# A change to a kernel

A Trainium2 kernel in raw Bass. Each change is traced through the code before it is run; then its result is given, and at the end why.

## The inputs

From the reference program:

~~~python
kernel_name = 'mk_recurrent_d1_jaxref_r4_1ce301'
~~~

The reference program's inputs, by name, type and shape:

~~~text
L0_attn_x: float32 [2, 2048, 256]
L0_attn_W_qkv: float32 [768, 256]
L0_attn_W_proj: float32 [256, 256]
L0_attn_b_proj: float32 [256]
L0_attn_ln_gamma: float32 [256]
L0_attn_ln_beta: float32 [256]
L0_attn_spatial_centers: float32 [256, 2]
L0_ffn_wqkv: float32 [2, 256, 1536]
L0_ffn_q_scale: float32 [2, 64]
L0_ffn_k_scale: float32 [2, 64]
L0_ffn_wo: float32 [2, 512, 256]
L0_ffn_ln_g: float32 [2, 256]
L0_ffn_ln_b: float32 [2, 256]
L0_ffn_w1: float32 [2, 256, 1364]
L0_ffn_b1: float32 [2, 1364]
L0_ffn_w2: float32 [2, 682, 256]
L0_ffn_b2: float32 [2, 256]
~~~

## The kernel

This version passes the check below. Parts that the changes do not touch are left out, as marked.

~~~python
from contextlib import ExitStack
import numpy as np
import concourse.bass as bass
from concourse import mybir
ACT = mybir.ActivationFunctionType
ALU = mybir.AluOpType
AX = mybir.AxisListType
F32 = mybir.dt.float32
F32R = mybir.dt.float32r
BF16 = mybir.dt.bfloat16
I32 = mybir.dt.int32
B, N, D = 2, 2048, 256
NT = N // 128
H, HD = 16, 16
# ... lines 15 to 17 left out
HT = 6
HREM = HID - 5 * 128
DEPTH = 2
# ... lines 21 to 23 left out
class Line:
    def __init__(self, sem):
        self.new_sem, self.ops, self.sem = sem, [], None
    def phase(self, name):
        self.before = self.last() if self.sem is not None else None
        self.sem, self.n = self.new_sem(name), 0
    def do(self, fn, *waits):
        self.n += 1
        self.ops.append((waits, fn, self.sem, 1))
        return (self.sem, self.n)
    def plain(self, fn):
        self.ops.append(((), fn, None, 0))
    def last(self):
        return (self.sem, self.n) if self.n else self.before
    def hold(self, *waits):
        self.ops.append((waits, None, None, 0))
    def branch(self, flag, *waits):
        self.ops.append((waits, flag, "branch", 0))
    def join(self, *waits):
        self.ops.append((waits, None, "join", 0))
    def emit(self, eng):
        seen = {}
        for waits, fn, sem, inc in self.ops:
            for w in waits:
                if w is not None and w[1] > seen.get(w[0], 0):
# ... lines 49 to 62 left out
class Queue(Line):
    def __init__(self):
        self.ops, self.landed = [], {}
    def load(self, sem, out, in_, *waits):
        self.landed[sem] = self.landed.get(sem, 0) + 16
        self.ops.append((waits, lambda e: e.dma_start(out, in_), sem, 16))
        return (sem, self.landed[sem])
def build(nc, i, out):
# ... lines 71 to 79 stand in the diff
    s_xsw = [[[sem(f"xsw{n}{b}{r}") for r in range(2)] for b in range(B)] for n in range(2 * DEPTH)]
    s_xs0 = sem("xs0")
    def phase(name, landed=None, waiting=None):
        before = [l.last() for l in lines] if pe.sem is not None else []
        before += sp.landed.items() if landed is None else landed
        for l in lines:
# ... lines 86 to 89 left out
    dr = lambda name, shape, dt=F32: nc.dram_tensor(name, shape, dt).ap()
    qk3 = dr("qk3", [2, 3, 256, B * N], BF16)
    mrow = dr("mrow", [3, B, H, N], BF16)
    mrow2 = dr("mrow2", [3, B, H, N], BF16)
    s_d = dr("s_d", [B * N, D])
    dmax_d = dr("dmax_d", [128])
    v_d = dr("v_d", [B, 128, NT * H * 17])
    eb_d = dr("eb_d", [128, 3 * 256])
    xs_d = [dr(f"xs{n}", [B, N + 1, 128]) for n in range(2 * DEPTH)]
    R = sb("R", [128, B, NT, D])
# ... lines 100 to 103 left out
    def tokens(ap, b, t, n):
        return ap[b * N + 128 * t:b * N + 128 * (t + n), :].rearrange("(j p) d -> p j d", p=128)
    xs_stored = {}
    def xs_store(n, b, t, count, wait):
        s = s_xsw[n][b][t // count % 2]
        l = sp.load(s, xs_d[n][b, 1 + 128 * t:1 + 128 * (t + count), :].rearrange("(j p) d -> p j d", p=128),
                    R[:, b, t:t + count, 128:256], wait, (s, sp.landed[s]) if s in sp.landed else None)
        for x in range(count):
# ... lines 112 to 116 left out
    def rsqrt_bits(r, v, tmp, *wait):
        d = dve.do(lambda e: e.tensor_scalar(r.bitcast(I32), v.bitcast(I32), 1, None, op0=ALU.logical_shift_right), *wait)
        d = dve.do(lambda e: e.tensor_scalar(r.bitcast(I32), r.bitcast(I32), -1.0, float(0x5F3759DF), op0=ALU.mult, op1=ALU.add), d)
        for _ in range(3):
            d = pool.do(lambda e: e.tensor_tensor(tmp, r, r, op=ALU.mult), d)
            d = pool.do(lambda e: e.tensor_tensor(tmp, tmp, v, op=ALU.mult), d)
            d = pool.do(lambda e: e.tensor_scalar(tmp, tmp, -0.5, 1.5, op0=ALU.mult, op1=ALU.add), d)
            d = pool.do(lambda e: e.tensor_tensor(r, r, tmp, op=ALU.mult), d)
        return d
    def rsqrt_start(r, v, tmp, wait):
        a = act.do(lambda e: e.activation(tmp, v, ACT.Ln, scale=65536.0), wait)
        return act.do(lambda e: e.activation(r, tmp, ACT.Exp, scale=-0.5, bias=eight[0:r.shape[0], :]), a, eight_set)
    def rsqrt_end(r, v, tmp, a):
        d = dve.do(lambda e: e.scalar_tensor_tensor(tmp, r, -0.5, r, op0=ALU.mult, op1=ALU.mult), a)
        d = dve.do(lambda e: e.tensor_tensor(tmp, tmp, v, op=ALU.mult), d)
        return dve.do(lambda e: e.scalar_tensor_tensor(r, tmp, 1.5, r, op0=ALU.add, op1=ALU.mult), d)
    def split(raw, hi, lo, wait, engine=None):
# ... lines 134 to 138 left out
    free = (nc.sbuf_base + 31) // 32 * 32
    class Area:
        def __init__(self, at, end):
            self.at, self.end = at, end
        def new(self, name, shape, dt=F32):
            t = nc.alloc_sbuf_tensor_at(name, shape, dt, offset=self.at)
            self.at += (int(np.prod(shape[1:])) * (2 if dt == BF16 else 4) + 31) // 32 * 32
            assert self.at <= self.end, name
            return t
        def skip(self, size):
            self.at += size
    room = Area(free, nc.sbuf_usable_end)
    QS0 = room.new("QS0", [128, 4, N], BF16)
    KS0 = room.new("KS0", [128, 4, N], BF16)
    at_v1 = room.at
    VB = [None, room.new("V1", [128, NT, H, 17])]
    at_begin = room.at
    VB[0] = room.new("V0", [128, NT, H, 17])
    SBs = [room.new("SBa", [128, 8, D])]
    room.skip(7680)
    at_small = room.at
    MX = room.new("MX", [16, 8])
    KM = room.new("KM", [128, B])
    ccol = room.new("ccol", [128, 3, 2])
    dm, dsc, dgt = (room.new(name, [128, 1]) for name in ("dm", "dsc", "dgt"))
    room.skip(64)
    EB = room.new("EB", [128, 3, 256])
    SBs.append(room.new("SBb", [128, 8, D]))
    at_oc = room.at
    OC = room.new("OC", [128, 2, 4, 512])
    at_second = room.at
# ... lines 170 to 176 stand in the diff
    gamB, betB, bpB = (room.new(name, [128, D]) for name in ("gamB", "betB", "bpB"))
    wp = room.new("wp", [128, 2, D])
    half = room.new("half", [128, 2])
    st2 = [room.new(f"st2{n}", [128, 6]) for n in range(2)]
    mv2 = room.new("mv2", [128, NT, 2])
    ve2, rs2, tm2 = (room.new(f"{name}2", [128, NT]) for name in ("ve", "rs", "tm"))
    at_lims = room.at
    lims = room.new("lims", [128, 2, 32])
    lim2 = room.new("lim2", [128, 2])
    limr = room.new("limr", [1, 2])
    chunks = (1, 2, 3, 0)
    def base_rows(t, n):
        c = chunks.index(t // 4)
        r = 4 * (c % 2) + t % 4
        return SBs[c // 2][:, r:r + n, :]
# ... lines 192 to 203 left out
    pb = Area(at_p, at_rest)
    XH = [pb.new(f"XH{n}", [128, 2, 512], F32R) for n in range(2)]
    XL = [pb.new(f"XL{n}", [128, 2, 512], F32R) for n in range(2)]
    onesb = pb.new("onesb", [128, 4, 128], F32R)
    SQ = [pb.new(f"SQ{n}", [128, 512], F32R) for n in range(2)]
# ... lines 209 to 218 left out
    s_mr = [sem(f"mr{b}") for b in range(B)]
# ... lines 220 to 225 left out
    for t in range(4):
        xl[0, t] = sp.load(sx[7 + t], R[:, 0, t:t + 1, :], tokens(i["x"], 0, t, 1))
    lw = sp.load(s_w, Wraw[:, :, :], i["wqkv_t"].rearrange("(k p) e -> p k e", p=128))
    lid = sp.load(s_c[0], ident[:, :], i["ident"])
    for c in range(1, 8):
        b, t = divmod(4 * c, NT)
        l = sp.load(sx[c - 1], R[:, b, t:t + 4, :], tokens(i["x"], b, t, 4))
# ... lines 233 to 238 left out
    for b in range(B):
# ... lines 240 to 242 left out
    for b in range(B):
        ns_set = pool.do(lambda e, b=b: e.memset(NS[b], 1.0))
    km_set = pool.do(lambda e: e.memset(KM[:, :], 1.0))
    for n in range(2 * DEPTH):
        for b in range(B):
            sp.load(s_xs0, xs_d[n][b, 0:1, :], zero[:, :], z1)
    for b in range(B):
# ... lines 250 to 255 left out
    def next_bank(use):
        uses.append(use)
        n = len(uses) - 1
        return bank(2 + n % 5), freed[uses[n - 5]] if n >= 5 else None
# ... lines 260 to 262 left out
    def ones_of_stack(n):
        done["kones0"] = pool.do(lambda e: e.memset(KS0[96:128, n, :], 1.0), pool.last())
# ... lines 265 to 286 left out
    def x_t(n):
        c, kf = divmod(n, 2)
# ... lines 289 to 294 left out
    def x_hi(n):
        c, kf = divmod(n, 2)
        done["x_hi", n] = act.do(lambda e: e.activation(XH[c % 2][:, kf, :], bank(kf), ACT.Copy),
                                 done["x_t", n], past("qk_mm", 4 * c - 5), past("v_mm", 2 * c - 3))
    def x_lo(n):
        c, kf = divmod(n, 2)
# ... lines 301 to 305 left out
        for n, (w, x, kf) in enumerate(((0, 0, 0), (0, 0, 1), (1, 0, 0), (1, 0, 1), (0, 1, 0), (0, 1, 1))):
# ... lines 307 to 309 left out
    def qk_mm(u):
        c, m = divmod(u, 4)
        X2 = (XH[c % 2], XL[c % 2])
        gb, free = next_bank(("qk", u))
# ... lines 314 to 339 left out
    def norm_mm(u):
        c, m = divmod(u, 4)
        done["norm_mm", u] = pe.do(lambda e: e.matmul(bank(7), onesb[:, m, :], SQ[u % 2][:, :], start=(m == 0), stop=(m == 3)),
                                   done["qk_sq", u], done["ones"], past("norm_max", c - 1))
    def norm_max(c):
        b, n = divmod(c, 4)
        dve.do(lambda e: e.tensor_scalar(NS[b][32 * n:32 * n + 16, :], bank(7)[0:16, :], 1e-9, 4e9, op0=ALU.max, op1=ALU.min),
               done["norm_mm", 4 * c + 3], ns_set)
        done["norm_max", c] = dve.do(lambda e: e.tensor_reduce(MX[:, c:c + 1], bank(7)[32:48, :], AX.X, ALU.max), done["norm_mm", 4 * c + 3])
    def v_mm(n):
        c, j2 = divmod(n, 2)
        X2 = (XH[c % 2], XL[c % 2])
        gb, free = next_bank(("v", n))
        held["v", n] = gb
        for jj in range(2):
            j = 2 * j2 + jj
            w = three(c, gb[:, 256 * jj:256 * jj + 256], 2, lambda w, x, kf: X2[x][:, kf, 128 * j:128 * j + 128],
                      lambda w, x, kf: W2[w][:, kf, 512:768], free)
# ... lines 358 to 365 left out
    def shift_scale(b):
        km = KM[:, b:b + 1]
        for n in range(4):
            d = dve.do(lambda e, n=n: e.tensor_reduce(KM[32 * n:32 * n + 16, b:b + 1], MX[:, 4 * b:4 * b + 4], AX.X, ALU.max),
# ... lines 370 to 372 left out
    def shift_root(b):
        a = act.do(lambda e: e.activation(NS[b], NS[b], ACT.Ln, scale=KM[:, b:b + 1]), done["shift_scale", b])
        done["shift_root", b] = act.do(lambda e: e.activation(NS[b], NS[b], ACT.Exp, scale=0.5), a)
# ... lines 376 to 379 left out
    def bias_stages():
# ... lines 381 to 384 left out
        def squares():
            d = pool.do(lambda e: e.tensor_tensor(flat(dx), flat(dx), flat(dx), op=ALU.mult), done["d"])
            d = pool.do(lambda e: e.tensor_tensor(flat(dy), flat(dy), flat(dy), op=ALU.mult), d)
            done["d"] = pool.do(lambda e: e.tensor_tensor(flat(dx), flat(dx), flat(dy), op=ALU.add), d)
# ... lines 389 to 392 left out
        def greatest():
            d = dve.do(lambda e: e.tensor_reduce(dm[:, :], flat(dx), AX.X, ALU.max), done["d"])
            l = sp.load(s_dm[0], dmax_d.rearrange("(p a) -> p a", a=1), dm[:, :], d)
            done["d"] = sp.load(s_dm[1], dmr, dmax_d.partition_broadcast(128), l)
        def scale():
            d = dve.do(lambda e: e.tensor_reduce(dm[:, :], dmr, AX.X, ALU.max), done["d"])
# ... lines 399 to 402 left out
        def bias():
            a = act.do(lambda e: e.activation(EB[:, :, :], dx, ACT.Exp, scale=dsc[:, :]), done["d"])
            done["bias"] = dve.do(lambda e: e.memset(EB[0:1, 0, :], 1.0), a)
        return [lambda j=j: differences(j) for j in range(3)] + [squares, roots, greatest, scale, bias]
    def stack_pieces(QS, KS, n, gi, shift, *waits):
        b, g = divmod(gi, 4)
        pieces = []
        for dst, part, s, w in ((QS, QPART, s_q[n], 0), (KS, KPART, s_k[n], 1)):
            for x in range(6):
                src = qk3[w, part[x], 64 * g:64 * g + 64, b * N:b * N + N].rearrange("(h d) n -> d h n", d=16)
                pieces.append(lambda dst=dst, x=x, s=s, src=src: sp.load(s, dst[16 * x:16 * x + 16, :, :], src, *waits))
        pieces.append(lambda: sp.load(s_q[n], QS[96:99, :, :], shift[:, b, 4 * g:4 * g + 4, :], *waits))
# ... lines 415 to 418 left out
    def first_stack(n):
        if n == 0:
            done["pieces"] = stack_pieces(QS0, KS0, 0, 0, mrow, *[done["stored", u] for u in range(12, 16)], done["shift_stored", 0], mz, done["kones0"])
# ... lines 422 to 428 left out
    once = [(w_split, -.5 + .01 * n, n) for n in range(2)] + [(w_split, .2, 2), (ones_round, .1, 0), (shift_scale, 4.3, 0), (shift_root, 4.46, 0), (shift, 4.62, 0)]
    once += [(ones_of_stack, 2.5 + .5 * n, n) for n in range(4)] + [(first_stack, 5.3 + .12 * n, n) for n in range(13)]
    second = {x_stats: -.06, x_rsqrt: .15, x_norm: .2}
    todo = [(second.get(stage, c + at[n]) if c == 1 else c + at[n], stage, len(at) * c + n)
            for stage, at in place for c in range(8) for n in range(len(at))]
    todo += [(at, stage, n) for stage, at, n in once]
# ... lines 435 to 441 stand in the diff
        known = {}
        if not first:
            pool.do(lambda e: e.memset(KS[0][96:128, :, :], 1.0))
        kones = pool.do(lambda e: e.memset(KS[1][96:128, :, :], 1.0))
        loads = {}
        s_free = [None] * 2
        def load_stacks(gi):
            n = gi % 2
            loads[gi] = load_stack(QS[n], KS[n], n, gi, shift, *waits(gi), s_free[n])
        if first:
            loads[0] = first
        else:
            load_stacks(0)
        sp.load(s_m, gamB[:, :], i["ln_gamma"].partition_broadcast(128))
        sp.load(s_m, betB[:, :], i["ln_beta"].partition_broadcast(128))
        sp.load(s_m, bpB[:, :], i["b_proj"].partition_broadcast(128))
        sp.load(s_m, half[:, :], i["half"])
# ... lines 459 to 468 stand in the diff
        beside = {}
        def later(k, fn):
            beside.setdefault(k, []).append(fn)
        def xn(b, t):
            return base_rows(t, 1)[:, 0, :] if again else R[:, b, t, :]
        def base_sums(t):
            b, t = divmod(t, NT)
            d = dve.do(lambda e: e.bn_stats(st2[t % 2][:, :], xn(b, t)), *base_waits)
            base_done["sums"] = dve.do(lambda e: e.bn_aggr(mv2[:, t, :], st2[t % 2][:, :]), d)
        def base_var(_):
            base_done["var"] = dve.do(lambda e: e.tensor_scalar(ve2[:, :], mv2[:, :, 1], LN_EPS, None, op0=ALU.add), base_done["sums"])
        def base_rsqrt(_):
            base_done["rsqrt"] = rsqrt_start(rs2[:, :], ve2[:, :], tm2[:, :], base_done["var"])
        def base_rsqrt_end(_):
            base_done["rsqrt"] = rsqrt_end(rs2[:, :], ve2[:, :], tm2[:, :], base_done["rsqrt"])
        def base(t):
            b, t = divmod(t, NT)
            v = base_rows(t, 1)[:, 0, :]
            d = dve.do(lambda e: e.tensor_scalar(v, xn(b, t), mv2[:, t, 0:1], rs2[:, t:t + 1], op0=ALU.subtract, op1=ALU.mult),
                       base_done["rsqrt"], stored.get(4 * (b - 1) + t // 4), *base_waits)
# ... lines 489 to 521 stand in the diff
            j = r % 16
            acc = 6 + k // 16 % 2
# ... lines 524 to 536 stand in the diff
        def divide(k, wait):
            gi, r = divmod(k, 64)
            b, g = divmod(gi, 4)
            c, m = chunks[r // 16], k // 16
            acc = 6 + m % 2
            odd = g % 2
            o = OC[:, g // 2, chunks.index(c), :]
            def sums():
                d = dve.do(lambda e: e.stream_shuffle(SH[:, :], bank(acc), [15 if odd else 16] * 32), wait, known.get("lims"))
                post["sums"] = dve.do(lambda e: e.tensor_scalar(SH[:, :], SH[:, :], 1e-30, None, op0=ALU.max), d)
            def least():
                dve.do(lambda e: e.tensor_reduce(lims[:, 0, m:m + 1], SH[:, :], AX.X, ALU.min), post["sums"])
            def greatest():
                known["lims"] = dve.do(lambda e: e.tensor_reduce(lims[:, 1, m:m + 1], SH[:, :], AX.X, ALU.max), post["sums"])
            def ratio(cols=slice(0, 512)):
                post["ratio"] = dve.do(lambda e: e.reciprocal(RC[:, cols], SH[:, cols]), post["sums"], post.get("end"))
            def scale():
                if not odd:
                    d = dve.do(lambda e: e.scalar_tensor_tensor(o, bank(acc), half[:, 0:1], RC[:, :], op0=ALU.mult, op1=ALU.mult),
                               post["ratio"], lm, oc_free.get(c))
# ... lines 557 to 563 stand in the diff
            at = (2, 3, 5, 6, 7, 8) if m < 30 else (1, 1, 2, 3, 5, 6)
            if m == 31:
                steps = [sums, lambda: ratio(slice(0, 256)), lambda: ratio(slice(256, 512)), *steps[2:]]
                at = (0, 1, 2, 3, 3, 8, 9)
            for x, fn in zip(at, steps):
# ... lines 569 to 592 stand in the diff
            if again:
                later(k0, lambda b=b: base_waits.extend(again(b, [stored.get(4 * (b - 1) + c) for c in range(4)])))
            for t in range(NT):
                later(k0 + t, lambda t=t, b=b: base_sums(NT * b + t))
                later(k0 + 22 + 2 * t, lambda t=t, b=b: base(NT * b + t))
            later(k0 + NT + 1, lambda: base_var(0))
            later(k0 + NT + 2, lambda: base_rsqrt(0))
            later(k0 + NT + 4, lambda: base_rsqrt_end(0))
# ... lines 601 to 610 stand in the diff
                fn()
        return step, known
    def sums_in_range(known, gb, *waits):
        for lim, op in ((0, ALU.min), (1, ALU.max)):
            d = dve.do(lambda e, lim=lim, op=op: e.tensor_reduce(lim2[:, lim:lim + 1], lims[:, lim, :], AX.X, op), known["lims"])
            w = pe.do(lambda e, lim=lim: e.transpose(gb[0:1, 128 * lim:128 * lim + 128], lim2[:, lim:lim + 1], ident[:, :]), d, *waits)
            d = dve.do(lambda e, lim=lim, op=op: e.tensor_reduce(limr[:, lim:lim + 1], gb[0:1, 128 * lim:128 * lim + 128], AX.X, op), w)
# ... lines 618 to 620 left out
    def maxima():
        px = Area(at_p, at_rest)
        mx = [px.new(f"Xmx{n}", [128, 4, NT]) for n in range(2)]
        mx2 = [px.new(f"Xmx2{n}", [128, 4, NT]) for n in range(2)]
# ... lines 625 to 628 left out
        sfree, mxfree, nmfree, done = [None] * 2, [None] * 2, [None] * 2, []
        bfree = [None, None]
        rfree = None
        nb = 0
        for gi in range(8):
            b, g = divmod(gi, 4)
            n = gi % 2
            for dst, part, w in ((QS, QPART, 0), (KS, KPART, 1)):
                for x in range(6):
                    src = qk3[w, part[x], 64 * g:64 * g + 64, b * N:b * N + N].rearrange("(h d) n -> d h n", d=16)
                    l = sp.load(s_q[n], dst[n][16 * x:16 * x + 16, :, :], src, sfree[n])
            for h in range(4):
                for qt in range(NT):
                    f = nb % 2
                    nb += 1
                    for c in range(4):
                        w = pe.do(lambda e, f=f, c=c, h=h, qt=qt, n=n: e.matmul(
                            bank(4 * f + c), QS[n][0:96, h, 128 * qt:128 * qt + 128], KS[n][0:96, h, 512 * c:512 * c + 512],
# ... lines 647 to 659 stand in the diff
            d = dve.do(lambda e, n=n, pb=pb: e.scalar_tensor_tensor(rr[:, :], pb, -1.0, NM[n][:, 0, :], op0=ALU.mult, op1=ALU.subtract), d, rfree)
            bfree[f] = d
            d = dve.do(lambda e, n=n: e.tensor_copy(NM[n][:, 1, :], rr[:, :]), d)
            rfree = dve.do(lambda e, n=n: e.tensor_tensor(NM[n][:, 2, :], rr[:, :], NM[n][:, 1, :], op=ALU.subtract), d)
            nmfree[n] = sp.load(s_mx[n], mrow2[:, b, 4 * g:4 * g + 4, :].rearrange("s h (t p) -> (h t) s p", p=128), NM[n][:, :, :], rfree)
        return nmfree
    WPIECES = 12
    Wl, Wh, Ol, Oh, Wraw2, Oraw = (nc.alloc_sbuf_tensor_at(name, shape, dt, offset=free + 1024 * at) for name, shape, dt, at in (
# ... lines 668 to 676 left out
    def split_piece(raw, hi, lo, wait, first, second):
        a = first.do((lambda e: e.activation(hi, raw, ACT.Copy)) if first is act else (lambda e: e.tensor_copy(hi, raw)), wait)
        return [a, second.do(lambda e: e.tensor_tensor(lo, raw, hi.bitcast(F32), op=ALU.subtract), a)]
    def split_weights(layer, n, first, second=dve):
        if n < 8:
            k, c = n // 4, slice(384 * (n % 4), 384 * (n % 4) + 384)
            weights["split", layer, n] = split_piece(Wraw2[:, k, c], Wh[:, k, c], Wl[:, k, c], weights["w", layer], first, second)
        else:
            weights["split", layer, n] = split_piece(Oraw[:, n - 8, :], Oh[:, n - 8, :], Ol[:, n - 8, :], weights["o", layer], first, second)
    def first_weights(later, freed):
        later(449, lambda: load_weights(0, freed()))
        for n in range(WPIECES):
            later(466 + 3 * n, lambda n=n: split_weights(0, n, dve))
    def last_of_a(later):
        waits = []
        later(1, lambda: shift_scale(1))
        later(3, lambda: shift_root(1))
        later(5, lambda: shift(1))
        stages = bias_stages()
        for n, fn in enumerate(stages):
            later((8, 9, 10, 12, 16, 36, 42, 44)[n], fn)
        later(45, lambda: waits.extend((done["shift_stored", 1], done["bias"])))
        later(66, keep)
        return waits
    def keep():
        s_keep = sem("keep")
        for b in range(B):
            sp.load(s_keep, v_d[b], VB[b][:, :, :, :].rearrange("p t h d -> p (t h d)"), v1, past("v_raw", 15))
        done["kept"] = sp.load(s_keep, eb_d, EB[:, :, :].rearrange("p j n -> p (j n)"), done["bias"])
    banks = [past("x_lo", 14), past("x_lo", 15)] + [None] * 5 + [past("norm_max", 7)]
    for n in range(len(uses) - 5, len(uses)):
        banks[2 + n % 5] = freed[uses[n]]
    phase("M", qk_written, (pool,))
    m_step, m_known = attention("M", mrow, lambda gi: (*qk_written, done["shift_stored", gi // 4], mz), (v1,),
                                first=(done["stack", 12], done["stack", 11]), begin=last_of_a, end=first_weights, banks=banks)
    begin = Area(at_begin, at_small)
    head = Area(begin.at, begin.end)
    R2 = [begin.new(f"R2{n}", [128, 128]) for n in range(3)]
    hh = [begin.new(f"hh{n}", [128, 256], F32R) for n in range(2)]
# ... lines 716 to 722 left out
    head.end = begin.at
# ... lines 724 to 733 left out
    KH = [rest.new(f"KH{b}", [128, 4, 2, 128], F32R) for b in range(B)]
    tail_at = rest.at + 2048
    KL = [rest.new(f"KL{b}", [128, 4, 2, 128], F32R) for b in range(B)]
# ... lines 737 to 747 left out
    VR = [[None] * 3 for b in range(B)]
    for n in range(3):
        for b in range(B):
            VR[b][n] = v_places[n].new(f"VR{b}{n}", [128, 512])
    sg, sxx, sss = ([a.new(f"{name}{n}", [128, 2, D]) for n in range(2)] for name, a in zip(("sg", "sx", "ss_"), outs))
    tab = [area.new(f"tab{n}", [128, 4, 4, LD]) for n, area in enumerate((quarter[2], quarter[1], more))]
# ... lines 754 to 765 left out
    tab.append(more.new("tab3", [128, 4, 4, LD]))
    class Half:
        def __init__(self, n, area):
# ... lines 769 to 771 left out
            self.hh = new("fhh", [128, 2, 512], F32R)
# ... lines 773 to 782 left out
    s_r2 = [[sem(f"r2{layer}{n}") for n in range(3)] for layer in range(DEPTH)]
    s_w1 = [sem(f"w1{layer}") for layer in range(DEPTH)]
    s_w2 = [sem(f"w2{layer}") for layer in range(DEPTH)]
    s_wc = [sem(f"wc{layer}") for layer in range(DEPTH)]
    s_fr = [[sem(f"fr{layer}{b}") for b in range(B)] for layer in range(DEPTH)]
    s_sx, s_ss, s_out = ([sem(f"{name}{n}") for n in range(2)] for name in ("osx", "oss", "out"))
# ... lines 789 to 797 stand in the diff
    m_time = lambda k: MTIME * (k - STEPS - LAG) - GAP
    table_of = ["exp"]
    ready = {}
    R_done = {(b, t): None for b in range(B) for t in range(NT)}
    def need_exp():
        if table_of[0] != "exp":
            exp_and_ln()
            table_of[0] = "exp"
    def everything():
        return [l.last() for l in lines]
# ... lines 808 to 811 left out
    def whole(n, t):
        return table(n, t).unsqueeze(1).to_broadcast([128, LH, 2, 32])
    def rotate(line, out, src, n, t, *waits):
        for a in range(2):
            d = line.do(lambda e, a=a: e.tensor_tensor(
                out[:, :, a, :], src[:, :, 1 - a, :], table(n, t)[:, a:a + 1, :].to_broadcast([128, LH, 32]), op=ALU.mult), *waits)
        return d
    def load_scales(layer, *waits):
        for n, name in enumerate(("q_scale", "k_scale")):
# ... lines 821 to 827 left out
    def scale_table(layer, n):
        for m in range(4):
            src = (qsB if m % 2 == 0 else qsS)[:, m // 2:m // 2 + 1, :, :].to_broadcast([128, 4, 2, 32])
# ... lines 831 to 847 left out
    def attention_layer(layer, T, before, before_q, before_kl, before_scores, before_v, before_p):
# ... lines 849 to 852 left out
        def next_bank(use):
            n = 0 if use[0] == "o" and use[1] >= NI - 3 else (uses[0] - EARLY + 1) % 3
            if layer == 0 and uses[0] < EARLY:
                n = 0
            uses[0] += 1
            if n in users:
                free = freed[users[n]]
# ... lines 860 to 866 stand in the diff
        def load_r2(x):
            b, t = tile(x)
            xs = [xs_stored[2 * layer, b, y] for y in (t - 1, t) if y >= 0]
            r2_load[x] = sp.load(s_r2[layer][x % 3], R2[x % 3][:, :], xs_d[2 * layer][b, 128 * t:128 * t + 128, :],
                                 *xs, past("h_t", x - 3), *before())
        def h_t(x):
            b, t = tile(x)
            gb, free = next_bank(("h", x))
            held["h", x] = gb = gb[:, 0:256]
            pe.do(lambda e: e.transpose(gb[:, 0:128], R[:, b, t, 0:128], ident[:, :]), free, R_done[b, t], *before())
            w = pe.do(lambda e: e.transpose(gb[:, 128:256], R2[x % 3][:, :], ident[:, :]), r2_load[x])
            done["h_t", x] = w
        def h_hi(x):
            gb = held["h", x]
            done["h_hi", x] = act.do(lambda e: e.activation(hh[x % 2][:, :], gb, ACT.Copy), done["h_t", x], past("v_mm", x - 2), *before())
        def h_lo(x):
            gb = held["h", x]
            freed["h", x] = done["h_lo", x] = dve.do(lambda e: e.tensor_tensor(
                hl[x % 2][:, :], gb, hh[x % 2][:, :].bitcast(F32), op=ALU.subtract), done["h_hi", x], past("v_mm", x - 2), *before())
        def project(x, name, part):
            gb, free = next_bank((name, x))
            held[name, x] = gb
            H2, W2 = (hh[x % 2], hl[x % 2]), (Wh, Wl)
            split = [t for n in range(8) for t in weights["split", layer, n]]
            for kf in range(2):
                for y, (l, r) in enumerate(((0, 0), (0, 1), (1, 0))):
                    w = pe.do(lambda e, a=H2[l][:, 128 * kf:128 * kf + 128], c=W2[r][:, kf, 512 * part:512 * part + 512],
                              z=3 * kf + y: e.matmul(gb, a, c, start=(z == 0), stop=(z == 5)),
                              done["h_hi", x], done["h_lo", x], *split, free)
            done[name + "_mm", x] = w
        def q_mm(x):
            project(x, "q", 0)
        def k_mm(x):
            project(x, "k", 1)
        def v_mm(x):
            project(x, "v", 2)
# ... lines 903 to 921 left out
        def q_add(x):
            n = x % 2
            done["q_add", x] = pool.do(lambda e: e.tensor_tensor(
                qa[n][:, :, :, :], qa[n][:, :, :, :], qb[:, :, :, :], op=ALU.add), done["q_rot", x])
# ... lines 926 to 930 left out
        def n_fold(x):
            v = sq[x % 2]
            done["n_fold", x] = pool.do(lambda e: e.tensor_tensor(
                v[:, :, 0:32], v[:, :, 0:32], v[:, :, 32:64], op=ALU.add), done["q_sq", x], done["k_sq", x])
        def n_sum(x):
            n = x % 2
            d = dve.do(lambda e: e.tensor_reduce(ss[n][:, :], sq[n][:, :, 0:32], AX.X, ALU.add), done["n_fold", x])
# ... lines 938 to 946 left out
        def k_scale(x):
            n = x % 2
            k2 = kr[n][:, :, :, :].rearrange("p h a d -> p h (a d)")
            done["k_scale", x] = pool.do(lambda e: e.tensor_tensor(
                k2, k2, sr[n][:, 8:16].unsqueeze(2).to_broadcast([128, LH, LD]), op=ALU.mult), done["n_end", x], done["k_raw", x])
# ... lines 952 to 957 left out
        def k_add(x):
            n = x % 2
            done["k_add", x] = pool.do(lambda e: e.tensor_tensor(
                ka[n][:, :, :, :], ka[n][:, :, :, :], kb[:, :, :, :], op=ALU.add), done["k_rot", x])
        def heads_t(x, name, src, ready):
            gb, free = next_bank((name, x))
# ... lines 964 to 978 left out
            freed["qt", x] = done["q_lo", x] = dve.do(lambda e: e.tensor_tensor(
                QL[x % 2][:, :, :], gb, QH[x % 2][:, :, :].bitcast(F32), op=ALU.subtract), done["q_hi", x])
# ... lines 981 to 991 left out
        def scores(z):
            x, p = divmod(z, 4)
            b, t = tile(x)
            cols, parts = keys(t)
            k = len(parts)
            for y, (Q, K) in enumerate(((QH, KH), (QH, KL), (QL, KH))):
                for h in range(2):
                    w = pe.do(lambda e, h=h, y=y, a=Q[x % 2][64 * h:64 * h + 64, p, :],
                              c=K[b][64 * h:64 * h + 64, p, 0:k, :].rearrange("p t k -> p (t k)"): e.matmul(
                        lbank(3 + h)[:, cols], a, c, start=(y == 0), stop=(y == 2)),
                        done["q_hi", x], done["q_lo", x], done["k_hi", x], done["k_lo", x], past("mask_min", z - 1), *before_scores())
            done["scores", z] = w
# ... lines 1004 to 1036 left out
        def p_copy(z):
            k = len(keys(tile(z // 4)[1])[1])
            pb = held["p", z]
# ... lines 1040 to 1060 left out
        def o_mm(x):
            gb, free = next_bank(("o", x))
# ... lines 1063 to 1104 left out
    def ffn_layer(layer, T, attn, before, before_late):
        last = layer == DEPTH - 1
# ... lines 1107 to 1144 left out
        def x_t(n):
            q, kf = divmod(n, 2)
# ... lines 1147 to 1151 left out
        def x_affine(n):
            q, kf = divmod(n, 2)
# ... lines 1154 to 1156 left out
        def x_hi(n):
            q, kf = divmod(n, 2)
# ... lines 1159 to 1161 left out
        def x_lo(n):
            q, kf = divmod(n, 2)
# ... lines 1164 to 1168 left out
        def hidden(v, name, mt):
# ... lines 1170 to 1172 left out
            free = freed[users[n]] if n in users else attn["mask_min", 4 * NI - 1]
# ... lines 1174 to 1229 left out
        def set_u5(half):
            ready["u5", layer, half] = dve.do(lambda e: e.tensor_copy(
                halves[half].u5[:, :], ucol[:, :].to_broadcast([128, 512])), ready["wc", layer], *waits(half * NG // 2))
        def second(v):
            q, m = divmod(v, HT)
            split = [t for n in range(HT) for t in ready["W2", layer, n]]
            free = None if m else past("add", q - 1) if q else attn["p_copy", 4 * NI - 1]
# ... lines 1237 to 1241 left out
            for y in range(4):
                acc = lbank(5 + y // 2)[:, 256 * (y % 2):256 * (y % 2) + 256]
                cols = slice(128 * y, 128 * y + 128)
                for z, (l, r) in enumerate(pairs):
                    w = pe.do(lambda e, a=l[:, cols], c=r[:, m, :], acc=acc, y=y, z=z, k=len(pairs): e.matmul(
                        acc, a, c, start=(m == 0 and z == 0 and y % 2 == 0), stop=(m == HT - 1 and z == k - 1), skip_group_check=True),
                        done["u_hi", v], done["u_lo", v], *split, free, attn["p_copy", 4 * NI - 2])
            done["second", v] = w
        def add(q):
            for b in range(B):
                v = R[:, b, 2 * q:2 * q + 2, :]
                d = dve.do(lambda e, b=b, v=v: e.tensor_tensor(
                    v, v, lbank(5 + b).rearrange("p (j d) -> p j d", j=2), op=ALU.add), done["second", HT * q + HT - 1])
                R_done[b, 2 * q] = R_done[b, 2 * q + 1] = done["add", q, b] = d
                if not last:
                    xs_store(2 * layer + 2, b, 2 * q, 2, d)
            done["add", q] = d
        def load_out(q):
            for b in range(B):
                waits = (past("plus_x", 2 * (q - 1) + b), *before_late())
                done["sx", q, b] = sp.load(s_sx[b], sxx[b][:, :, :], tokens(i["x"], b, 2 * q, 2), *waits)
                done["ss", q, b] = sp.load(s_ss[b], sss[b][:, :, :], tokens(s_d, b, 2 * q, 2), *waits, *(m_known["stored", 1, c] for c in range(4)))
        def tanh(n):
            q, b = divmod(n, 2)
            table_of[0] = "gelu"
            done["tanh", n] = act.do(lambda e: e.activation(sg[b][:, :, :], R[:, b, 2 * q:2 * q + 2, :], ACT.Tanh, scale=0.5),
                                     done["add", q, b], past("out", n - 2), *before_late())
        def silu(n):
            q, b = divmod(n, 2)
            v = sg[b][:, :, :]
            done["silu", n] = dve.do(lambda e: e.scalar_tensor_tensor(
                v, v, 1.0, R[:, b, 2 * q:2 * q + 2, :], op0=ALU.add, op1=ALU.mult), done["tanh", n])
# ... lines 1274 to 1277 left out
        def plus_x(n):
            q, b = divmod(n, 2)
            v = sg[b][:, :, :]
            d = done["plus_x", n] = dve.do(lambda e: e.scalar_tensor_tensor(
                v, v, 0.5, sxx[b][:, :, :], op0=ALU.mult, op1=ALU.add), done["times_s", n], done["sx", q, b])
            done["out", n] = sp.load(s_out[b], out[b, 256 * q:256 * q + 256, :].rearrange("(j p) d -> p j d", p=128), v, d)
        place = ((load_r2, (-21,)), (x_stats, (-15.67,)), (x_rsqrt, (-13.17,)), (x_norm, (-11.22,)), (x_norm2, (-11.21,)), (x_t, (-7.41, -5.67)), (x_affine, (-6.77, -3.07)),
# ... lines 1285 to 1287 left out
                 (second, (9.98, 11.29, 17.38, 19.99, 21.3, 25.21)), (add, (26.73,)))
        if last:
            place = ((load_r2, (-32.5,)), (x_stats, (-29.42,)), (x_rsqrt, (-14.51,)), (x_norm, (-11.81,)), (x_norm2, (-11.8,)), (x_t, (-7.41, -5.66)), (x_affine, (-6.77, -5.02)),
# ... lines 1291 to 1293 left out
                     (second, (9.98, 11.29, 15.64, 19.99, 21.3, 25.21)), (add, (26.73,)), (load_out, (18,)), (tanh, (28.23, 28.75)),
                     (silu, (29.55, 30.21)), (times_s, (31.47, 32.13)), (plus_x, (32.79, 33.5)))
        first = {load_r2: -21, x_stats: -15.67, x_rsqrt: -12.99}
        todo = [(T + FTIME * q + (first.get(stage, at[n]) if q == 0 else at[n]), lambda stage=stage, x=len(at) * q + n: stage(x))
                for stage, at in place for q in range(NG) for n in range(len(at))]
        if last:
            todo.append((T + FTIME * (NG - 1) + 5, lambda: ready.update(flag=sums_in_range(
                m_known, lbank(7), done["x_affine", 2 * NG - 1]))))
# ... lines 1302 to 1305 left out
    T = 0.0
    for layer in range(DEPTH):
        TF = T + 32.4 * LTIME
        after = lambda name, layer=layer: (lambda *_: gates[name, layer])
        none = lambda *_: ()
        if layer == 0:
# ... lines 1312 to 1318 stand in the diff
            gates[name, layer] = everything()
        todo += attn + ffn_layer(layer, TF, stages, after("heads"), after("attn"))
        todo += [(t, lambda name=name, gate=gate: gate(name)) for name, t in (
            ("weights", T + LTIME * (NI - 1 - 1.1)), ("heads", T + LTIME * (NI - 1 - .42)), ("attn", T + LTIME * (NI - 1 + 2.34)),
            ("early", TF + FTIME * (NG / 2 + 1.2)), ("late_x", TF + FTIME * (NG - 1) - 1.1), ("end", TF + FTIME * NG + 5))]
        t = T + LTIME * 5
        todo.append((t, lambda layer=layer: load_ffn_weights(layer, *(gates["end", 0] if layer else gates["all", "m"]))))
        todo += [(t + LTIME * (1.5 + n), lambda n=n, layer=layer: split_ffn_weights(layer, n)) for n in range(14)]
        if layer + 1 < DEPTH:
            todo.append((TF, lambda layer=layer: [l.phase(f"L{layer + 1}") for l in lines]))
            t = TF + 20
            todo.append((t, lambda layer=layer: load_weights(layer + 1, *gates["attn", layer])))
            todo.append((t, lambda layer=layer: load_scales(layer + 1, *gates["attn", layer])))
            todo += [(t, lambda n=n, layer=layer: load_table(layer + 1, n, *gates["attn", layer])) for n in range(4)]
            todo += [(t + 12 + 6 * n, lambda n=n, layer=layer: split_weights(layer + 1, n, act, pool)) for n in range(WPIECES)]
            todo.append((TF + FTIME + 16, lambda layer=layer: swap_scales(layer + 1)))
# ... lines 1335 to 1338 left out
    m_stored = [lambda c=c: m_known["stored", B - 1, c] for c in chunks]
    todo += [(m_time(k), lambda k=k: m_step(k)) for k in range(FIRST, STEPS + LAG + 20)]
    todo += [(m_time(494) + .01, lambda: m_gate("begin", *m_stored[:2], lambda: done["kept"])),
             (m_time(STEPS) + .01, lambda: m_gate("scores")), (m_time(STEPS + LAG - 1) + .001, lambda: m_gate("values")),
             (m_time(STEPS + LAG + 6) + .01, lambda: m_gate("all", *m_stored)),
             (m_time(STEPS + LAG) + .02, lambda: [l.phase("L0") for l in lines])]
# ... lines 1345 to 1355 left out
    written = tuple(sp.landed.items())
    for l in (*lines, sp):
        l.branch(flag, ready["flag"])
    phase("X")
# ... lines 1360 to 1362 left out
    for b in range(B):
        sp.load(s_kept, VB[b][:, :, :, :].rearrange("p t h d -> p (t h d)"), v_d[b])
    kept2 = sp.load(s_kept, EB[:, :, :].rearrange("p j n -> p (j n)"), eb_d)
    def xn_again(b, waits):
        for c in range(4):
            l = sp.load(s_ag[c], base_rows(4 * c, 4), tokens(i["x"], b, 4 * c, 4), waits[c])
            for t in range(4 * c, 4 * c + 4):
                d = dve.do(lambda e, t=t: e.bn_stats(st2[t % 2][:, :], base_rows(t, 1)[:, 0, :]), l)
                d = dve.do(lambda e, t=t: e.bn_aggr(mv2[:, t, :], st2[t % 2][:, :]), d)
        d = dve.do(lambda e: e.tensor_scalar(ve2[:, :], mv2[:, :, 1], LN_EPS, None, op0=ALU.add), d)
        d = rsqrt(rs2[:, :], ve2[:, :], tm2[:, :], d)
        for t in range(NT):
            d = dve.do(lambda e, t=t: e.tensor_scalar(base_rows(t, 1)[:, 0, :], base_rows(t, 1)[:, 0, :], mv2[:, t, 0:1], rs2[:, t:t + 1],
# ... lines 1376 to 1378 left out
    step, y_known = attention("Y", mrow2, lambda gi: shifts, (kept2,), again=xn_again)
    for k in range(STEPS + LAG + 20):
# ... lines 1381 to 1384 left out
    for q in range(NG):
        for b in range(B):
            l = [sp.load(s_y[n], P[n][:, 0:512].rearrange("p (j d) -> p j d", j=2), tokens(src, b, 2 * q, 2), d)
                 for n, src in enumerate((i["x"], s_d))]
            x, so, g = (P[n][:, 0:512] for n in range(3))
            y = R[:, b, 2 * q:2 * q + 2, :].rearrange("p j d -> p (j d)")
            a = act.do(lambda e, g=g, y=y: e.activation(g, y, ACT.Tanh, scale=0.5), d)
            d = dve.do(lambda e, g=g, y=y: e.scalar_tensor_tensor(g, g, 1.0, y, op0=ALU.add, op1=ALU.mult), a)
            d = dve.do(lambda e, g=g, so=so: e.tensor_tensor(g, g, so, op=ALU.mult), d, l[1])
            d = dve.do(lambda e, g=g, x=x: e.scalar_tensor_tensor(g, g, 0.5, x, op0=ALU.mult, op1=ALU.add), d, l[0])
            d = sp.load(s_y[2], out[b, 256 * q:256 * q + 256, :].rearrange("(j p) d -> p j d", p=128), P[2][:, 0:512].rearrange("p (j d) -> p j d", j=2), d)
# ... lines 1396 to 1426 left out
    before, own = np.where(j >= a, 0.0, -1e30), np.where(j <= a, 0.0, -1e30)
    mask = np.concatenate([before, own, before], axis=1).astype(f)
    return {"ident": np.eye(128, dtype=f), "ones": ones, "half": half, "rot": np.ascontiguousarray(rot), "mask": mask}
def arrays_of(inputs):
# ... lines 1431 to 1434 left out
    order = [[(4 * (2 * k + (r % 32) // 16) + r // 32) * HD + r % 16 for r in range(128)] for k in range(2)]
# ... lines 1436 to 1469 left out
~~~

## The check

Each version is built for the chip and then run in the instruction-level simulator with its race detector on. The run must end, and the outputs must be finite and agree with the reference within bounds. A version can fail by a data race, a semaphore race, a deadlock, NaN or inf, wrong values, a read of memory that it has not written, or a refusal by the build. The simulator fills memory that was never written with NaN and refuses most reads of bytes that still belong to an earlier tile.

## Change 1, to the kernel above

~~~diff
--- before.py
+++ after.py
@@ -71,9 +71,9 @@
     ctx = ExitStack()
     sb = lambda name, shape, dt=F32, c=ctx: c.enter_context(nc.sbuf_tensor(name, shape, dt))
     sem = lambda name: ctx.enter_context(nc.semaphore(name))
-    ps = [ctx.enter_context(nc.psum_tensor(f"ps{n}", [128, 1024], F32)) for n in range(4)]
-    def bank(n):
-        return ps[n // 2][:, 512 * (n % 2):512 * (n % 2) + 512]
+    ps = ctx.enter_context(nc.psum_tensor("ps", [128, 4096], F32))
+    def bank(n, count=1):
+        return ps[:, 512 * n:512 * (n + count)]
     pe, act, dve, pool = (Line(lambda ph, n=n: sem(f"{n}_{ph}")) for n in ("pe", "act", "dve", "pool"))
     sp = Queue()
     lines = (pe, act, dve, pool)
@@ -170,7 +170,7 @@
     QS = (QS0, room.new("QS1", [128, 4, N], BF16))
     KS = (KS0, room.new("KS1", [128, 4, N], BF16))
     at_p = room.at
-    P = [room.new(f"P{n}", [128, 1024]) for n in range(6)]
+    P = [room.new(f"P{n}", [128, 1536]) for n in range(4)]
     at_rest = room.at
     SH = room.new("SH", [128, 512])
     RC = room.new("RC", [128, 512])
@@ -435,7 +435,8 @@
     for at, stage, n in sorted(todo, key=lambda s: s[0]):
         stage(n)
     qk_written = [done["stored", u] for u in range(28, 32)]
-    STEPS, LAG, NP = 512, 2, 6
+    STEPS, LAG, NP = 512, 2, 4
+    GROUPS = -(-4 * STEPS // 3)
     def attention(tag, shift, waits, kept, first=None, again=None, begin=None, end=None, banks=None):
         s_m = sem(tag + "m")
         s_so = [sem(f"{tag}so{n}") for n in range(4)]
@@ -459,10 +460,8 @@
         lm = sp.load(s_m, wp[:, :, :], i["wproj"].rearrange("k p d -> p k d"))
         load_stacks(1)
         pb = pool.do(lambda e: e.tensor_tensor(betB[:, :], betB[:, :], bpB[:, :], op=ALU.add), lm, kones)
-        sfree = known["slots"] = [(banks[2 * n], banks[2 * n + 1]) if banks else () for n in range(3)]
-        pfree = [None] * NP
-        accfree = known["accumulators"] = [banks[6], banks[7]] if banks else [None, None]
-        slots, unit = [0, 1, 2], [0]
+        bfree = known["banks"] = [(t,) for t in banks] if banks else [()] * 8
+        pfree = [()] * NP
         base_done = {}
         stored = {}
         oc_free = {}
@@ -489,33 +488,34 @@
             p = pool.do(lambda e: e.tensor_tensor(v, v, gamB[:, :], op=ALU.mult), d, lm)
             base_done[b, t] = pool.do(lambda e: e.tensor_tensor(v, v, betB[:, :], op=ALU.add), p, pb)
         exp_done = {}
-        def scores(k):
-            gi, r = divmod(k, 64)
-            c, j = chunks[r // 16], r % 16
-            n = gi % 2
-            for p in range(2):
-                s = slots.pop(0)
-                slots.append(s)
-                for h in range(2):
-                    hh = 2 * p + h
-                    w = pe.do(lambda e, s=s, h=h, hh=hh: e.matmul(
-                        ps[s][:, 512 * h:512 * h + 512], KS[n][0:99, hh, 128 * j:128 * j + 128],
-                        QS[n][0:99, hh, 512 * c:512 * c + 512], start=True, stop=True),
-                        *loads[gi], kones if n or not first else None, *sfree[s])
-                u = unit[0] % NP
-                unit[0] += 1
-                a = act.do(lambda e, s=s, u=u: e.activation(P[u][:, :], ps[s][:, :], ACT.Exp), w, pfree[u])
-                sfree[s] = (a,)
+        def scores(m):
+            s, p = 3 * (m % 2), m % NP
+            units = range(3 * m, min(3 * m + 3, 4 * STEPS))
+            for x, u in enumerate(units):
+                k, hh = divmod(u, 4)
+                gi, r = divmod(k, 64)
+                c, j, n = chunks[r // 16], r % 16, gi % 2
+                w = pe.do(lambda e, x=x, hh=hh, j=j, c=c, n=n: e.matmul(
+                    bank(s + x), KS[n][0:99, hh, 128 * j:128 * j + 128], QS[n][0:99, hh, 512 * c:512 * c + 512], start=True, stop=True),
+                    *loads[gi], kones if n or not first else None, *bfree[s + x])
+                if r == 63 and hh == 3:
+                    s_free[n] = w
+                    if gi + 2 < 8:
+                        load_stacks(gi + 2)
+            size = len(units)
+            a = act.do(lambda e: e.activation(P[p][:, 0:512 * size], bank(s, size), ACT.Exp), w, *pfree[p])
+            for x, u in enumerate(units):
+                bfree[s + x] = (a,)
+                k = u // 4
+                c, j = chunks[k % 64 // 16], k % 16
+                t = a
                 if c == 0 and j < 3:
                     np_ = 128 if j < 2 else 1
-                    v = P[u][0:np_, :].rearrange("p (h q) -> p h q", h=2)[:, :, 1:257]
-                    a = dve.do(lambda e, v=v, np_=np_: e.tensor_tensor(
-                        v, v, EB[0:np_, j:j + 1, :].to_broadcast([np_, 2, 256]), op=ALU.mult), a, *kept)
-                exp_done[k, p] = (a, u)
-            if r == 63:
-                s_free[n] = w
-                if gi + 2 < 8:
-                    load_stacks(gi + 2)
+                    v = P[p][0:np_, 512 * x + 1:512 * x + 257]
+                    t = dve.do(lambda e, v=v, np_=np_, j=j: e.tensor_tensor(v, v, EB[0:np_, j, :], op=ALU.mult), a, *kept)
+                exp_done[u] = (t, P[p][:, 512 * x:512 * x + 512])
+            if m == GROUPS - 1:
+                known["scores"] = w
         def values(k):
             gi, r = divmod(k, 64)
             b, g = divmod(gi, 4)
@@ -524,13 +524,14 @@
             odd = g % 2
             vf = VB[b][:, j, :, :].rearrange("p h d -> p (h d)")
             for hh in range(4):
-                a, u = exp_done[k, hh // 2]
+                u = 4 * k + hh
+                a, p = exp_done[u]
                 v0 = 17 * (4 * g + hh) - (16 if odd else 0)
                 lhs = vf[:, v0:v0 + 32]
-                w = pe.do(lambda e, hh=hh, lhs=lhs, u=u: e.matmul(
-                    bank(acc)[32 * hh:32 * hh + 32, :], lhs, P[u][:, 512 * (hh % 2):512 * (hh % 2) + 512],
-                    start=(j == 0), stop=(j == 15), skip_group_check=True), a, *kept, accfree[acc - 6])
-                pfree[u] = w
+                w = pe.do(lambda e, hh=hh, lhs=lhs, p=p: e.matmul(
+                    bank(acc)[32 * hh:32 * hh + 32, :], lhs, p,
+                    start=(j == 0), stop=(j == 15), skip_group_check=True), a, *kept, *bfree[acc])
+                pfree[u // 3 % NP] = (w,)
             if j == 15:
                 divide(k, w)
         post = {}
@@ -557,7 +558,7 @@
                 else:
                     d = dve.do(lambda e: e.scalar_tensor_tensor(RC[:, :], bank(acc), half[:, 1:2], RC[:, :], op0=ALU.mult, op1=ALU.mult),
                                post["ratio"])
-                accfree[acc - 6] = post["end"] = d
+                bfree[acc], post["end"] = (d,), d
             def both():
                 post["end"] = dve.do(lambda e: e.tensor_tensor(o, o, RC[:, :], op=ALU.add), post["end"])
             steps = [sums, ratio, scale, both, least, greatest] if odd else [sums, ratio, scale, least, greatest]
@@ -569,24 +570,20 @@
                 later(k + LAG + x, fn)
             if g == 3:
                 for tt in range(4):
-                    later(k + LAG + (9 + tt if m < 31 else 3 + tt // 2), lambda tt=tt: project(b, c, tt))
-        projected = {}
-        def project(b, c, tt):
-            if tt == 0:
-                projected["slot"] = slots.pop(0 if (b, c) != (B - 1, chunks[-1]) else -1)
-            s = projected["slot"]
+                    later(k + LAG + (9 + tt if m < 31 else 3 + tt // 2), lambda tt=tt: project(b, c, tt, acc if m < 31 else tt // 2))
+        def project(b, c, t, on):
             for kf in range(2):
                 w = pe.do(lambda e, kf=kf: e.matmul(
-                    ps[s][:, 256 * tt:256 * tt + 256], OC[:, kf, chunks.index(c), 128 * tt:128 * tt + 128], wp[:, kf, :],
-                    start=(kf == 0), stop=(kf == 1)), post["end"], lm, *sfree[s])
-            if tt == 3:
-                v = base_rows(4 * c, 4)
-                d = dve.do(lambda e: e.tensor_tensor(v, ps[s][:, :].rearrange("p (t d) -> p t d", t=4), v, op=ALU.add),
-                           w, *[base_done[b, 4 * c + x] for x in range(4)])
-                sfree[s] = (d,)
+                    bank(on)[:, 256 * (t % 2):256 * (t % 2) + 256], OC[:, kf, chunks.index(c), 128 * t:128 * t + 128], wp[:, kf, :],
+                    start=(kf == 0), stop=(kf == 1)), post["end"], lm, *bfree[on])
+            if t % 2:
+                v = base_rows(4 * c + t - 1, 2)
+                d = dve.do(lambda e: e.tensor_tensor(v, bank(on).rearrange("p (t d) -> p t d", t=2), v, op=ALU.add),
+                           w, *[base_done[b, 4 * c + x] for x in (t - 1, t)])
+                bfree[on] = (d,)
+            if t == 3:
                 oc_free[c] = w
-                slots.append(s)
-                known["stored", b, c] = stored[4 * b + c] = sp.load(s_so[c], tokens(s_d, b, 4 * c, 4), v, d)
+                known["stored", b, c] = stored[4 * b + c] = sp.load(s_so[c], tokens(s_d, b, 4 * c, 4), base_rows(4 * c, 4), d)
         base_waits = begin(later) if begin else []
         for b in range(B):
             k0 = 36 + 256 * b + 20 * b
@@ -601,10 +598,9 @@
         if end:
             end(later, lambda: s_free[0])
         def step(k):
-            if k < STEPS:
-                scores(k)
-                if k == STEPS - 1:
-                    known["scores"], known["order"] = pe.last(), tuple(slots)
+            for m in ((4 * k // 3,), (4 * k // 3,), (4 * k // 3, 4 * k // 3 + 1))[k % 3]:
+                if m < GROUPS:
+                    scores(m)
             if LAG <= k < STEPS + LAG:
                 values(k - LAG)
             for fn in beside.pop(k, ()):
@@ -647,13 +643,13 @@
                             start=True, stop=True), l, bfree[f])
                     for c in range(2):
                         d = dve.do(lambda e, f=f, c=c, h=h, qt=qt, n=n: e.tensor_reduce(
-                            (mx if c == 0 else mx2)[n][:, h, qt:qt + 1], ps[2 * f + c][:, :], AX.X, ALU.max), w, mxfree[n])
+                            (mx if c == 0 else mx2)[n][:, h, qt:qt + 1], bank(4 * f + 2 * c, 2), AX.X, ALU.max), w, mxfree[n])
                     bfree[f] = d
             sfree[n] = w
             d = dve.do(lambda e, n=n: e.tensor_tensor(mx[n][:, :, :], mx[n][:, :, :], mx2[n][:, :, :], op=ALU.max), d)
             f = nb % 2
             nb += 1
-            pb = ps[2 * f][0:64, 0:128]
+            pb = bank(4 * f)[0:64, 0:128]
             w = pe.do(lambda e, n=n, pb=pb: e.transpose(pb, mx[n][:, :, :].rearrange("p h t -> p (h t)"), ident[:, :]), d, bfree[f])
             mxfree[n] = w
             d = dve.do(lambda e, n=n, pb=pb: e.tensor_scalar(NM[n][:, 0, :], pb, -1.0, None, op0=ALU.mult), w, nmfree[n])
@@ -789,9 +785,8 @@
     NI = B * NT
     NG = NT // 2
     def lbank(n):
-        if n in (0, 7):
-            return bank(6 if n == 0 else 7)
-        return bank(2 * m_known["order"][(n - 1) // 2] + (n - 1) % 2)
+        return bank(LBANKS[n])
+    LBANKS = (6, 2, 3, 4, 5, 0, 1, 7)
     LTIME, FTIME = 13.05, 22.61
     MTIME, GAP, EARLY = 1.84, 1.0, 6
     FIRST = 490
@@ -860,7 +855,7 @@
             elif layer > 0:
                 free = None
             else:
-                free = m_known["accumulators"][0] if n == 0 else m_known["slots"][m_known["order"][0]][0]
+                free, = m_known["banks"][LBANKS[n]]
             users[n] = use
             return lbank(n), free
         r2_load = {}
@@ -1312,7 +1307,7 @@
             attn, stages = attention_layer(
                 layer, T, after("begin", "m"), after("scores", "m"), after("scores", "m"), after("values", "m"),
                 lambda x: gates["begin" if x < 2 else "values" if x < 4 else "all", "m"],
-                lambda: (*m_known["slots"][m_known["order"][2]], m_known["accumulators"][1]))
+                lambda: [t for n in (5, 6, 7) for t in m_known["banks"][LBANKS[n]]])
         else:
             attn, stages = attention_layer(layer, T, after("early", 0), none, after("late_x", 0), after("end", 0), none, none)
         def gate(name, layer=layer):
~~~

### Trace

1. The diff, in order.
   - PSUM: four `[128, 1024]` tensors become one `[128, 4096]`, with `bank(n, count)`.
   - `P`: six tiles of 1024 become four of 1536.
   - `NP` becomes 4, and `GROUPS` is new.
   - `sfree`, `accfree` and `slots` become one `bfree` table, exported as `known["banks"]`.
   - `scores` goes by groups of three units, over banks 0-2 and 3-5.
   - `values` reads a P slice per unit.
   - `divide` stores `bfree[acc]`.
   - `project` moves from a score slot to the accumulator bank, or to banks 0 and 1 for m = 31.
   - `step` schedules groups.
   - `maxima` takes its PSUM views through `bank`.
   - `LBANKS` is now a fixed tuple that `lbank` goes by; the first `free` of `next_bank` and the `before_p` lambda read the new table.

2. Space. PSUM: 4096 fp32 is 16 KiB per partition, eight banks, as four times 4 KiB was. `P`: 4 × 6144 = 24576 bytes against 6 × 4096 = 24576, so `at_rest` does not move. The printed later use, `P[n][:, 0:512]` for n < 3, stays inside.

3. Does every unit get scored before `values`? `GROUPS` = ceil(2048/3) = 683.
   - Step 0 issues m=0, step 1 m=1, step 2 m=2 and 3, step 3 m=4.
   - `values(0)` at step 2 needs units 0-3, which are groups 0 and 1. `values(1)` at step 3 needs groups 1 and 2.
   - At the end, step 511 issues 2044//3 = 681, and step 512 issues 682 (683 is filtered out). Group 682 holds units 2046 and 2047.
   - `values(511)` runs at step 513, so both exist.
   - `known["scores"]` is now set at step 512; the "scores" gate sits at `m_time(STEPS) + .01`, just after it.

4. Can ACT overwrite a P slot whose last reader is not yet recorded? Slot 1 is reused by m=5 at step 4. Group 1 is units 3, 4, 5, and unit 5 is read in `values(1)` at step 3. Slots 2 and 3 are reused at step 5; their units 6-11 end in `values(2)` at step 4. Slot 0 is reused by m=8 at step 6; units 12-14 were read in `values(3)` at step 5. The pattern repeats every three steps. `pfree[u // 3 % NP] = (w,)` holds the last reader, and the Trainium skill states that matmuls complete in program order. The DVE `EB` multiply precedes that reader through `exp_done`. Closed.

5. Score banks. `w` waits on `*bfree[s + x]`, and each group stores `(a,)` into every bank it used. The ACT read spans up to three adjacent banks, 1536 elements, below the skill's ScalarE limit of 4K in PSUM, and the skill says one instruction may read several banks. Each matmul output is 512 columns of one bank.

6. Stacks. A group may straddle a boundary: units with `r == 63 and hh == 3` store `s_free[n]` at that unit and load gi+2, while the next unit uses the other n. The last unit of gi=6 is 1791 in group 597, issued at step 448; `first_weights` reads `freed()` at step 449. Closed.

7. `project` in the steady state. For m < 30 the bank is `acc`; its tiles run at steps 16m+26 to 16m+29. The next `values` on that accumulator starts at step 16(m+2)+2 = 16m+34 and waits on `*bfree[acc]`, by then the DVE add. Tile 2 waits on the add of tiles 0 and 1. Each pair fills 512 columns; `start` of the second half clears bits only after the first half's group is finished. Closed.

8. `project` at m=31: tiles run at steps 516 and 517 on banks 0 and 1, last used by group 682. `LBANKS[5]` and `[6]` are 0 and 1, and `before_p` reads the table for banks 0, 1 and 7. Who reads that table first depends on left-out stage times; nothing printed contradicts it.

9. `project` at m=30: g = 3, acc = 6, k = 495. `scale` runs at step 495+2+2 = 499 and stores `bfree[6]`. The tiles now run at `k + LAG + 9 + tt`, steps 506 to 509, and write bank 6. In the old code they took a score slot, so bank 6 had no attention use after step 499.

10. Who else uses bank 6 then? `LBANKS[0]` is 6, and `next_bank` gives n = 0 to the first `EARLY` = 6 uses of layer 0. The first use takes `free, = m_known["banks"][LBANKS[n]]`, read when that stage is traced. Later uses take `freed[users[n]]`, a recurrent-layer token, and never look at `bfree` again.

11. Do early uses fall before or amid steps 506-509? `m_time(499)` = -28.6, `m_time(506)` = -15.72, `m_time(509)` = -10.2. The stage offsets of `attention_layer` are left out. Printed gates bound them: "begin" opens at `m_time(494) + .01` = -37.79. The gate named "weights" stands at `LTIME * (NI - 1 - 1.1)`, 14.36 before tile 31's origin, which suggests that a tile's `q_mm`, `k_mm` and `v_mm` lie at offsets below -14.36. "heads" stands at -5.5, and six early uses must fit before the score banks are released near -5. So tile 0's `h_t`, and most likely its `q_mm`, come before or among steps 506-509.

12. What orders them? `project` waits on `post["end"], lm, *bfree[on]`. `bfree[6]` is still the step 499 `scale` until tile 1's add; `h_hi` on ACT, `h_lo` on DVE and the readers of q and k never enter it. PE can therefore write bank 6 while ACT or DVE reads a held value there. In the other direction, an early matmul traced after tile 1 waits on `freed[users[0]]`, not on the DVE add that reads bank 6. The skill says different engines on one bank and quadrant collide unless separated by a semaphore, and PE queue order covers only PE against PE. The suspicion stays open: no printed wait closes it.

13. Remaining hunks. `maxima` views `bank(4f + 2c, 2)` are the same bytes as `ps[2f + c]`. `EB[0:np_, j, :]` is `[np_, 256]`, matching `v`. `free,` unpacks a one-element tuple in every entry of M.

14. Weighing. Score rotation, P reuse, stack loads and the final projection all close. The fault is bank 6, shared between the m=30 projection and the early recurrent matmuls, with neither table holding the other's readers. It depends on left-out stage times, but the printed gates point to overlap. Overwritten values would follow too, yet the race detector would meet the unordered PSUM accesses first. The forecast is a data race on bank 6.

Verdict before the run: it fails with a data race (chance of passing: 24 in 100).

### Result

The version failed with a data race.

~~~text
PsumBankConflict: PSUM bank conflict (core 0): Activation READ(ps) and the earlier PE WRITE(ps) both use PSUM bank 6, partitions 0-31, and nothing orders them: the earlier instruction is PE instruction #4592 and engine Activation is only synchronized with PE instructions through #4586.
Prior Instruction I-5764 :  PE Matmult out=[dt.float32@ps_set+3072:[[4096, 128], [1, 256]]] in=[dt.float32@wp_74_set+256:[[512, 128], [1, 256]], dt.float32@OC_62_set+3072:[[4096, 128], [1, 128]]] start_tensor_calc=False stop_tensor_calc=True tile_size=(128, 128) tile_position=(0, 0)  update:S[pe_M]++1
Current Instruction I-25079 : ACT Activation out=[dt.float32@sq0_125_set:[[1024, 128], [1, 512]]] in=[dt.float32@ps_set+3072:[[4096, 128], [1, 512]], 0, 1, 0] func=ActivationFunctionType.Square  update:S[act_M]++1
~~~

## Trying a fix

Step 12 found this fault. The earlier PE Matmult is kf=1 of tile 0 for m=30 (`wp` +256, `OC` +3072, `ps` +3072, so bank 6), PE #4592; the Activation `Square` reads bank 6 while synchronized only through #4586. The m=30 tiles need banks outside `LBANKS[0]`; `bfree` guards 0 and 1.

~~~diff
--- before.py
+++ after.py
@@ -571,5 +571,6 @@
             if g == 3:
                 for tt in range(4):
-                    later(k + LAG + (9 + tt if m < 31 else 3 + tt // 2), lambda tt=tt: project(b, c, tt, acc if m < 31 else tt // 2))
+                    later(k + LAG + (9 + tt if m < 30 else 9 + tt // 2 if m < 31 else 3 + tt // 2),
+                          lambda tt=tt: project(b, c, tt, acc if m < 30 else tt // 2))
         def project(b, c, t, on):
             for kf in range(2):
~~~

Bank 6 keeps step 499's `scale` as its last attention use. Tiles 0 and 1 fill bank 0 at step 506, tiles 2 and 3 bank 1 at 507; each pair shares a step, so no score group comes between its halves. Each pair waits on the last exp through `bfree`, and group 676 or 678 then waits on the add. All waits point backwards, so no deadlock is expected. Left-out reuse of P remains the main risk. Chance of passing: 77 in 100.

The patched version passed the check.

The run confirms the cure on these inputs: the m = 30 projection leaves bank 6, and no second fault shows. The patched version was not run on a chip. The new step and the new bank were tested only together. Given up: m = 30 no longer projects into its accumulator, and groups 676 and 678 wait on its adds. No other printed place shows the slip.

## Why change 1 failed

The deciding rule is from the Trainium skill's PSUM page: semaphores must keep two engines apart by bank and quadrant. PE queue order does not hold PE back from another engine's pending read. Before the change, a score slot was popped for the four tiles and `*sfree[s]` waited on, so the m = 30 projection stayed off the bank that the early recurrent uses take.

A run on a chip can be harmed: the same page says that two engines on one bank and quadrant at the same time collide, and here the matmul can also overwrite columns 0-255 (not run).

The trace in hindsight. Steps 9, 10 and 12 decided the case, and they hold: step 9 places the tiles on bank 6, step 10 finds `LBANKS[0]` there, and step 12 finds neither wait list holding the other's readers. Step 11 rested on left-out stage offsets and an inference from gate times; the message settles that the two uses meet without an order. Step 12's reverse direction, an early matmul that does not wait for the DVE add, is not named by the message; the patched version has no such add on bank 6 at m = 30. Step 8 also leaned on left-out times, and the passing run does not contradict it.

To carry over. When a change moves a PSUM write to another bank, list every other phase that maps the same bank through its own table. Check that accesses by different engines to the same quadrants of that bank are ordered, by a wait or a chain of waits, over the whole span where the two phases interleave.
